# A change to a kernel

A Trainium2 kernel in raw Bass. Each change is traced through the code before it is run; then its result is given, and at the end why.

## The inputs

From the reference program:

~~~python
kernel_name = 'mk_audio_tower_d4_tok_audfeat256_r4_a73a1d'
~~~

The reference program's inputs, by name, type and shape:

~~~text
x: float32 [16, 250, 64]
L0_tok_W_qry: float32 [64, 64]
L0_tok_W_key: float32 [64, 64]
L0_tok_v: float32 [64]
L0_tok_b: float32 [64]
L0_attn_in_proj_w: float32 [256, 64]
L0_attn_conv_w: float32 [128, 4]
L0_attn_conv_b: float32 [128]
L0_attn_x_proj_w: float32 [48, 128]
L0_attn_dt_proj_w: float32 [128, 16]
L0_attn_dt_proj_b: float32 [128]
L0_attn_A_log: float32 [128, 16]
L0_attn_D: float32 [128]
L0_attn_conv_w_b: float32 [128, 4]
L0_attn_conv_b_b: float32 [128]
L0_attn_x_proj_w_b: float32 [48, 128]
L0_attn_dt_proj_w_b: float32 [128, 16]
L0_attn_dt_proj_b_b: float32 [128]
L0_attn_A_b_log: float32 [128, 16]
L0_attn_D_b: float32 [128]
L0_attn_out_proj_w: float32 [64, 128]
L0_ffn_W_gat: float32 [64, 16]
L0_ffn_att_src: float32 [4, 4]
L0_ffn_att_dst: float32 [4, 4]
L0_ffn_b_gat: float32 [16]
L0_ffn_ln_gamma: float32 [16]
L0_ffn_ln_beta: float32 [16]
L0_ffn_W1: float32 [4, 64, 128]
L0_ffn_b1: float32 [4, 128]
L0_ffn_W2: float32 [4, 128, 64]
L0_ffn_b2: float32 [4, 64]
L0_ffn_edge_index: int32 [2, 262144]
L1_attn_time_w: float32 [512]
L1_attn_time_mix_k: float32 [1, 1, 64]
L1_attn_time_mix_v: float32 [1, 1, 64]
L1_attn_time_mix_r: float32 [1, 1, 64]
L1_attn_Wk: float32 [64, 64]
L1_attn_Wv: float32 [64, 64]
L1_attn_Wr: float32 [64, 64]
L1_attn_Wo: float32 [64, 64]
L1_ffn_Wq_pk: float32 [64, 512]
L1_ffn_pk_keys: float32 [2, 64, 8, 32]
L1_ffn_Wq: float32 [64, 512]
L1_ffn_keys_table: float32 [32768, 64]
L1_ffn_values_table: float32 [32768, 64]
L1_ffn_Wo: float32 [512, 64]
L2_attn_W_ih_0: float32 [256, 64]
L2_attn_W_hh_0: float32 [256, 256]
L2_attn_b_ih_0: float32 [256]
L2_attn_b_hh_0: float32 [256]
L2_attn_W_ih_1: float32 [256, 256]
L2_attn_W_hh_1: float32 [256, 256]
L2_attn_b_ih_1: float32 [256]
L2_attn_b_hh_1: float32 [256]
L2_attn_fc_w: float32 [64, 256]
L2_attn_fc_b: float32 [64]
L2_ffn_Wg: float32 [64, 8]
L2_ffn_bg: float32 [8]
L2_ffn_bias: float32 [8]
L2_ffn_W1: float32 [8, 64, 128]
L2_ffn_b1: float32 [8, 128]
L2_ffn_W2: float32 [8, 128, 64]
L2_ffn_b2: float32 [8, 64]
L3_attn_Wq: float32 [64, 512]
L3_attn_Wk: float32 [64, 512]
L3_attn_Wv: float32 [64, 512]
L3_attn_Wo: float32 [512, 64]
L3_ffn_Wr: float32 [64, 8]
L3_ffn_br: float32 [8]
L3_ffn_ln_g: float32 [8, 64]
L3_ffn_ln_b: float32 [8, 64]
L3_ffn_W1: float32 [8, 64, 256]
L3_ffn_b1: float32 [8, 256]
L3_ffn_W2: float32 [8, 256, 64]
L3_ffn_b2: float32 [8, 64]
~~~

## The kernel

This version passes the check below. Parts that the changes do not touch are left out, as marked.

~~~python
from contextlib import ExitStack
import concourse.bass as bass
from concourse import mybir
F32 = mybir.dt.float32
BF16 = mybir.dt.bfloat16
I32 = mybir.dt.int32
U32 = mybir.dt.uint32
ALU = mybir.AluOpType
ACT = mybir.ActivationFunctionType
AX = mybir.AxisListType
RMAX = bass.bass_isa.ReduceOp.max
P = 128
B = 16
# ... lines 14 to 19 left out
NT = N // TP
GT = 4
NG = NT // GT
GC = GT * TP
BANK = 512
# ... lines 25 to 33 left out
    def sb(self, name, shape, dt=F32):
        return self.ctx.enter_context(self.nc.sbuf_tensor(f"{self.name}_{name}", shape, dt))
    def ps(self, name, shape, dt=F32):
        return self.ctx.enter_context(self.nc.psum_tensor(f"{self.name}_{name}", shape, dt))
    def sem(self, name):
        return self.nc.alloc_semaphore(f"{self.name}_{name}")
    def block(self):
        return self.ctx.enter_context(self.nc.Block())
class Steps:
    def __init__(self, eng, sem, base=0):
        self.eng, self.sem, self.base, self.n = eng, sem, base, 0
    def done(self, ins):
        self.n += 1
        ins.then_inc(self.sem, 1)
    def then(self, ins):
        self.done(ins)
        self.eng.wait_ge(self.sem, self.base + self.n)
def bc(ap, shape):
    return ap.to_broadcast(shape)
def pool_windows(nc, g, A):
    HB = B // 2
    COLS = HB * T
    with Stage(nc, "pw") as s:
# ... lines 57 to 66 left out
        shifted, raised, done, steps_v = s.sem("shifted"), s.sem("raised"), s.sem("done"), s.sem("steps_v")
# ... lines 68 to 106 left out
        def _(act):
# ... lines 108 to 111 left out
            for w in range(WIN):
                act.wait_ge(summed, w + 1)
                nc.scalar.activation(work[:, w % 2], work[:, w % 2], ACT.Tanh, bias=bias[:]).then_inc(squashed, 1)
# ... lines 115 to 120 left out
            for bank in range(4):
                act.wait_ge(turned, bank + 1)
                for half in range(2):
                    dst = g.h[:, 32 // 2 * half + 4 * bank:32 // 2 * half + 4 * bank + 4, :]
                    src = proj[0:TP, bank, :].rearrange("p (t h c) -> p t h c", t=4, h=2)[:, :, half, :]
                    nc.scalar.copy(dst, src)
        @block.vector
        def _(dve):
            st = Steps(dve, steps_v)
# ... lines 130 to 147 left out
            for w in range(WIN):
                nc.vector.tensor_tensor(score[:, w], score[:, w], top[:], ALU.subtract).then_inc(shifted, 1)
# ... lines 150 to 161 left out
def normalise(nc, g, name, src=None, kept=None):
    with Stage(nc, name) as s:
        src = g.h if src is None else src
        xc = s.sb("xc", [TP, NT, C]) if kept is None else kept
# ... lines 166 to 169 left out
        ready, turned = s.sem("ready"), s.sem("turned")
        block = s.block()
        @block.vector
        def _(dve):
            st = Steps(dve, steps)
# ... lines 175 to 177 left out
            st.then(nc.vector.tensor_tensor(xc[:], src[:], bc(mean[:].unsqueeze(2), wide), ALU.subtract))
# ... lines 179 to 183 left out
            nc.vector.tensor_tensor(xc[:], xc[:], bc(mean[:].unsqueeze(2), wide), ALU.mult).then_inc(ready, 1)
# ... lines 185 to 192 left out
        def _(pe):
            pe.wait_ge(ready, 1)
# ... lines 195 to 199 left out
def choose_two(nc, s, dve, act_in, act_out, st, logits, gate, experts):
    shape = [TP, NT, experts]
    order, eq = s.sb("order", [TP, experts]), s.sb("eq", shape)
    first, second, left = s.sb("first", shape), s.sb("second", shape), s.sb("left", shape)
# ... lines 204 to 207 left out
    def dve_part():
        for e in range(experts):
            st.done(nc.vector.memset(order[:, e:e + 1], float(experts - e)))
        for n, (src, chosen) in enumerate(((logits, first), (left, second))):
# ... lines 212 to 216 left out
            if n == 0:
                st.then(nc.vector.scalar_tensor_tensor(out=left[:], in0=first[:], scalar=-3e38, in1=logits[:],
                                                       op0=ALU.mult, op1=ALU.add))
        nc.vector.tensor_tensor(diff[:], best[:, 1], best[:, 0], ALU.subtract).then_inc(act_in, 1)
# ... lines 221 to 228 left out
def route(nc, g, name, wg_src, biases, gate, experts):
    with Stage(nc, name) as s:
        wg, more = s.sb("wg", [C + 1, experts]), s.sb("more", [C + 1, experts])
        logits = s.sb("logits", [TP, NT, experts])
        bank = s.ps("bank", [TP, BANK])
        loads, steps = s.sem("loads"), s.sem("steps")
        w_ready, logits_ready, diff_ready, exp_ready = (s.sem(n) for n in ("w_ready", "logits_ready", "diff_ready", "exp_ready"))
        st = Steps(nc.vector, steps)
# ... lines 237 to 244 left out
        def _(pe):
            pe.wait_ge(loads, 16 * (1 + len(biases)))
            pe.wait_ge(w_ready, 1)
            for j in range(NT):
                ins = nc.tensor.matmul(bank[:, experts * j:experts * j + experts], g.xT[:, TP * j:TP * j + TP], wg[:],
# ... lines 250 to 256 left out
        def _(dve):
# ... lines 258 to 263 left out
            st.then(nc.vector.tensor_copy(logits[:].rearrange("p j e -> p (j e)"), bank[:, 0:NT * experts]))
            dve_part()
def run_experts(nc, g, name, gate, w1, w2, b2_src, experts, chunks, func, loads_first=()):
    K = experts * chunks
    W = experts * C
    with Stage(nc, name) as s:
# ... lines 270 to 274 left out
        loads, ready, raised, squashed = (s.sem(n) for n in ("loads", "ready", "raised", "squashed"))
# ... lines 276 to 283 left out
        def _(pe):
            pe.wait_ge(ready, 1)
            pe.wait_ge(loads, 16 * (1 + len(loads_first)))
            with pe.Fori(0, NG) as n:
                for k in range(K + 1):
                    if k < K:
                        if k >= 4:
                            pe.wait_ge(squashed, K * n + k - 3)
                        nc.tensor.matmul(up[:, k % 4, 0:GC], w1[:, P * k:P * k + P], g.xT[:, bass.ds(GC * n, GC)],
                                         start=True, stop=True).then_inc(raised, 1)
                    if k == 1:
                        pe.wait_ge(taken, n + 1)
                        for t in range(GT):
                            nc.tensor.matmul(down[:, t, 0:W], ones[:], b2[:], start=True, stop=False,
                                             skip_group_check=True)
                    if k:
# ... lines 300 to 302 left out
                        for t in range(GT):
                            ins = nc.tensor.matmul(down[:, t, C * e:C * e + C], hidden[:, c % 4, TP * t:TP * t + TP],
                                                   w2[:, c, :], start=False, stop=(c == K - 1), skip_group_check=True)
                        ins.then_inc(used, 1)
        @block.scalar
        def _(act):
            with act.Fori(0, NG) as n:
# ... lines 310 to 315 left out
        def _(dve):
            dve.sem_inc(taken, 1)
            nc.vector.memset(ones[:], 1.0).then_inc(ready, 1)
            with dve.Fori(0, NG) as n:
                dve.wait_ge(used, K * n + K)
                nc.vector.tensor_tensor(gated[:], down[:, :, 0:W].rearrange("p t (e c) -> p t e c", c=C),
                                        bc(gate[:, bass.ds(GT * n, GT), :].unsqueeze(3), [TP, GT, experts, C]),
# ... lines 323 to 327 left out
                part = g.h[:, bass.ds(GT * n, GT), :]
                nc.vector.tensor_tensor(part, part, summed[:], ALU.add).then_inc(added, 1)
                dve.wait_ge(added, n + 1)
def mamba(nc, g, A):
    DI, DS, DR, DC = 128, 16, 16, 4
    PAD = DC - 1
    HB = B // 2
    HN = HB * T
    QC = 2 * T
    with Stage(nc, "ma") as s:
# ... lines 338 to 351 left out
        rest = decay[0:96, 0].rearrange("p b t -> p (b t)")
        banks = s.ps("banks", [P, 8, BANK])
        loads, cleared, picked = s.sem("loads"), s.sem("cleared"), s.sem("picked")
        projected, evacuated, relued, split = s.sem("projected"), s.sem("evacuated"), s.sem("relued"), s.sem("split")
# ... lines 356 to 380 left out
        def _(pe):
# ... lines 382 to 389 left out
            for d in range(2):
# ... lines 391 to 406 left out
                pe.wait_ge(split, 2 * d + 2)
                for half in range(2):
                    with pe.Fori(0, DS) as n:
                        k = (2 * d + half) * DS + n
                        for row, free, ready in ((0, driven, b_ready), (DS, weighted, c_ready)):
# ... lines 412 to 416 left out
                            ins.then_inc(ready, 1)
# ... lines 418 to 424 left out
        def _(act):
            st = Steps(act, steps_a)
# ... lines 427 to 439 left out
            for d in range(2):
# ... lines 441 to 459 left out
                for half in range(2):
                    with act.Fori(0, DS // 2) as n2:
                        for b in range(2):
                            k = (2 * d + half) * DS + 2 * n2 + b
                            act.wait_ge(scanned, k + 1)
                            nc.scalar.activation(decay[:, b], delta[:, HB * half:HB * half + HB, :], ACT.Exp,
                                                 scale=a_log[:, d, bass.ds(2 * n2 + b, 1)]).then_inc(decay_ready, 1)
        @block.gpsimd
        def _(pool):
# ... lines 469 to 474 left out
            for d in range(2):
                pool.wait_ge(acc_ready, d + 1)
                for half in range(2):
                    part = acc[:, HB * half:HB * half + HB, :]
                    with pool.Fori(0, DS // 2) as n2:
                        for b in range(2):
# ... lines 481 to 483 left out
                            nc.gpsimd.tensor_tensor(part, part, state[:, b], ALU.add).then_inc(added, 1)
        @block.vector
        def _(dve):
            st = Steps(dve, steps_v)
# ... lines 488 to 492 left out
            for d in range(2):
# ... lines 494 to 509 left out
                for half in range(2):
                    dve.wait_ge(evacuated, done + 16 + 4 * half + 4)
                    cols = slice(HN * half, HN * half + HN)
                    if half or d:
                        dve.wait_ge(split, 2 * d + half)
                    rest4 = rest.rearrange("p (c n) -> p c n", c=4)
                    mine = bc_parts[:, cols].rearrange("p (c n) -> p c n", c=4)
                    st.then(nc.vector.tensor_tensor(rest4, banks[0:96, 4 * half:4 * half + 4, 0:QC], mine, ALU.subtract))
                    st.done(nc.vector.tensor_copy(bc_parts[32:64, cols], rest[32:64, :]))
                    st.then(nc.vector.tensor_copy(low[64:96, :], rest[64:96, :]))
                    nc.vector.tensor_tensor(bc_parts[64:96, cols], rest[64:96, :], low[64:96, :],
                                            ALU.subtract).then_inc(split, 1)
# ... lines 522 to 526 left out
                for half in range(2):
                    part = du[:, HB * half:HB * half + HB, :].rearrange("p (c b) t -> p c (b t)", b=2)
                    with dve.Fori(0, DS // 2) as n2:
                        for b in range(2):
# ... lines 531 to 536 left out
                            nc.vector.tensor_tensor(now4, banks[:, 0:4, 0:QC], part, ALU.mult).then_inc(driven, 1)
# ... lines 538 to 554 left out
            for q in range(4):
                dve.wait_ge(out_ready, q + 1)
                part = g.h[:, 8 * q:8 * q + 8, :]
                nc.vector.tensor_tensor(part, part, banks[0:TP, q, :].rearrange("p (j c) -> p j c", j=8), ALU.add)
def graph_experts(nc, g, A):
    E, HEADS, TOPS = 4, 4, 16
# ... lines 561 to 563 left out
    V = F + HEADS
# ... lines 565 to 567 left out
    with Stage(nc, "ge") as s:
        gate = s.sb("gate", [TP, NT, E])
        w1, w2 = s.sb("w1", [C + 1, E * P]), s.sb("w2", [P, E, C])
# ... lines 571 to 577 left out
        run_experts(nc, g, "gx", gate, w1, w2, A["L0_ffn_b2"], E, 1, ACT.Gelu,
                    ((w1[0:C, :], A["L0_ffn_W1"]), (w1[C:C + 1, :], A["L0_ffn_b1"]), (w2[:], A["L0_ffn_W2"])))
def make_tables(nc, g, A, s, nodes, own, keys, turns, E, HEADS, F, V, COLS, HIGH, ROUND):
# ... lines 581 to 632 left out
    def _(dve):
        st = Steps(dve, steps_v)
# ... lines 635 to 641 left out
        st.then(nc.vector.scalar_tensor_tensor(out=leaky[:], in0=leaky[:], scalar=0.2, in1=leaky[:], op0=ALU.mult, op1=ALU.max))
        dve.wait_ge(reduced, 1)
        st.then(nc.vector.tensor_tensor(bound[:], dst_score, bc(topmost[0:TP, :].unsqueeze(1), [TP, NT, HEADS]), ALU.add))
        st.then(nc.vector.scalar_tensor_tensor(out=bound[:], in0=bound[:], scalar=0.2, in1=bound[:], op0=ALU.mult, op1=ALU.max))
        st.then(nc.vector.scalar_tensor_tensor(out=dst_rows[0:TP, :, HEADS:], in0=bound[:], scalar=-HIGH, in1=leaky[:],
                                               op0=ALU.add, op1=ALU.max))
        nc.vector.tensor_tensor(own[:, :, F:V], leaky[:], dst_rows[0:TP, :, HEADS:], ALU.subtract).then_inc(own_in, 1)
# ... lines 649 to 652 left out
        st.then(nc.vector.tensor_scalar(tile[:], dst[:], float(TP // 2), 1.0 / TP, ALU.subtract, ALU.mult))
        st.then(nc.vector.tensor_scalar(tile[:], tile[:], ROUND, None, ALU.add))
        st.then(nc.vector.tensor_scalar(tile[:], tile[:], ROUND, None, ALU.subtract))
        st.then(nc.vector.scalar_tensor_tensor(out=keys[:], in0=tile[:], scalar=float(P - TP), in1=dst[:], op0=ALU.mult,
                                               op1=ALU.add))
        st.then(nc.vector.tensor_scalar(src[:], src[:], float(N - 1), 1.0, ALU.min, ALU.add))
        st.then(nc.vector.scalar_tensor_tensor(out=keys[:], in0=keys[:], scalar=4096.0, in1=src[:], op0=ALU.mult, op1=ALU.add))
# ... lines 660 to 671 left out
def walk_edges(nc, g, A, s, own, keys, turns, gate, E, HEADS, F, V, G):
# ... lines 673 to 684 left out
    total = s.sb("total", [TP, NT, V])
# ... lines 686 to 696 left out
    st_end = Steps(nc.vector, steps_end)
# ... lines 698 to 706 left out
    def _(pool):
        nc.gpsimd.iota(ramp_i[:], pattern=[[1, P]], base=0, channel_multiplier=0).then_inc(consts, 1)
        with pool.Fori(0, turns_of(pool)) as i:
            for b in range(2):
# ... lines 711 to 713 left out
                for k in range(G):
                    for rows, at, table in ((src_rows, src_at, g.src_table), (dst_rows, dst_at, g.dst_table)):
                        nc.gpsimd.indirect_dma_start(
                            out=rows[:, b, k, :], out_offset=None, in_=table,
                            in_offset=bass.IndirectOffsetOnAxis(ap=at[:, b, k:k + 1], axis=0)).then_inc(gathered[b], 16)
    @block.scalar
    def _(act):
        with act.Fori(0, turns_of(act)) as i:
# ... lines 722 to 729 left out
    def _(pe):
        pe.wait_ge(consts, 3)
        for q in range(2):
            nc.tensor.matmul(sums[:, q, 0:W], zeros[:, 0:TP], zeros[:, 0:W], start=True, stop=False,
                             skip_group_check=True)
        with pe.Fori(0, turns_of(pe)) as i:
            for b in range(2):
                pe.wait_ge(spread_ready, 2 * i + b + 1)
                for k in range(G):
                    for q in range(2):
                        half = spread[:, b, k, NT // 2 * q:NT // 2 * q + NT // 2, :].rearrange("p j v -> p (j v)")
                        ins = nc.tensor.matmul(sums[:, q, 0:W], row_hot[:, b, k, :], half, start=False, stop=False,
                                               skip_group_check=True)
                ins.then_inc(summed, 1)
    @block.vector
    def _(dve):
        st = Steps(dve, steps_v)
# ... lines 747 to 752 left out
        def pick(turn, b, st):
# ... lines 754 to 767 left out
        def spread_out(turn, b, st):
            dve.wait_ge(gathered[b], 256 * (turn + 1))
# ... lines 770 to 772 left out
            nc.vector.tensor_tensor(score[:], score[:], dst_rows[:, b, :, HEADS:], ALU.subtract).then_inc(score_in, 1)
            dve.wait_ge(summed, 2 * turn + b + 1)
# ... lines 775 to 778 left out
            dve.wait_ge(score_out, 2 * turn + b + 1)
# ... lines 780 to 786 left out
            dve.wait_ge(spread_ready, 2 * turn + b + 1)
# ... lines 788 to 791 left out
        with dve.Fori(0, count) as i:
            st = Steps(dve, steps_v, first + 2 * (PICK + SPREAD) * i)
# ... lines 794 to 797 left out
        st = st_end
        dve.wait_ge(summed, 2 * count + 2)
        for q in range(2):
            part = slice(NT // 2 * q, NT // 2 * q + NT // 2)
            st.done(nc.vector.tensor_tensor(total[:, part], sums[:, q, 0:W].rearrange("p (j v) -> p j v", v=V),
                                            own[:, part], ALU.add))
        dve.wait_ge(steps_end, st.n)
        den = total[:, :, F:V]
        st.then(nc.vector.tensor_scalar(den, den, 1e-16, None, ALU.add))
        st.then(nc.vector.reciprocal(den, den))
        agg = total[:, :, 0:F]
# ... lines 809 to 815 left out
        st.then(nc.vector.tensor_tensor(agg, agg, bc(mean[:].unsqueeze(2), wide), ALU.subtract))
# ... lines 817 to 827 left out
def rwkv(nc, g, A):
    with Stage(nc, "rw") as s:
        mix, rest = s.sb("mix", [C, 3]), s.sb("rest", [C, 3])
# ... lines 831 to 846 left out
        def _(sp):
# ... lines 848 to 851 left out
            for far in range(2):
                for n, name in enumerate(("time_curve", "time_steps")):
                    curve = A[name]
                    window = bass.AP(tensor=curve.tensor, offset=curve.shape[0] - 2 * TP - TP * far,
# ... lines 856 to 858 left out
        def _(dve):
            st = Steps(dve, steps_v)
# ... lines 861 to 863 left out
            st.then(nc.vector.tensor_scalar(rest[:], mix[:], -1.0, 1.0, ALU.mult, ALU.add))
            for n in range(3):
                st.then(nc.vector.tensor_scalar(mixed[:, n], x, mix[:, n:n + 1], None, ALU.mult))
                nc.vector.scalar_tensor_tensor(out=mixed[:, n, :, 1:T], in0=x[:, :, 0:T - 1], scalar=rest[:, n:n + 1],
# ... lines 868 to 886 left out
            for q in range(4):
                dve.wait_ge(out_ready, q + 1)
                part = g.h[:, 8 * q:8 * q + 8, :]
                nc.vector.tensor_tensor(part, part, banks[0:TP, q, :].rearrange("p (j c) -> p j c", j=8), ALU.add)
# ... lines 891 to 901 left out
        def _(pe):
# ... lines 903 to 914 left out
            for src, tri, bank, waits in ((k, steps, 0, ((k_ready, 1), (r_ready, 1))), (kv, decay, 4, ((kv_ready, 1),))):
# ... lines 916 to 918 left out
                for half in range(2):
                    for q in range(2):
                        out = banks[0:TP, bank + 2 * half + q, :]
# ... lines 922 to 937 left out
def memory_attention(nc, g, A):
    HEADS, D, KEYS, TOP = 8, C, 64, 16
# ... lines 940 to 945 left out
    with Stage(nc, "me") as s:
# ... lines 947 to 953 left out
        place, left = s.sb("place", [TP, 2, TOP], U32), s.sb("left", [TP, KEYS])
# ... lines 955 to 959 left out
        total = s.sb("total", [TP, 2, HEADS])
# ... lines 961 to 987 left out
        def _(pool):
            nc.gpsimd.iota(ramp_i[:], pattern=[[1, CAND]], base=0, channel_multiplier=0).then_inc(ramp_ready, 1)
            pool.wait_ge(mask_zero, 1)
            for n, start in enumerate((0, TP + TP)):
                part = mask[:, start:start + TP]
                nc.gpsimd.affine_select(out=part, in_=part, compare_op=ALU.is_ge, fill=-3e38, base=0,
                                        pattern=[[-1, TP]], channel_multiplier=1).then_inc(mask_ready, 1)
                pool.wait_ge(mask_ready, n + 1)
            with pool.Fori(0, B) as b:
                for e in range(2):
                    for head in range(HEADS):
                        unit = 2 * HEADS * b + HEADS * e + head
                        buf = head % 2
# ... lines 1001 to 1003 left out
                        for k in range(TOP):
                            nc.gpsimd.indirect_dma_start(
                                out=rows[:, buf, k, :], out_offset=None, in_=table,
                                in_offset=bass.IndirectOffsetOnAxis(ap=row[:, e, head, k:k + 1], axis=0)) \
                                .then_inc(gathered[buf], 16)
        @block.vector
        def _(dve):
            def tile_of(b, e):
                return 2 * b + e
            def choose(j, e, head, st):
                if head == 0:
                    dve.wait_ge(sims_ready, j + 1)
                for p in range(2):
# ... lines 1017 to 1022 left out
                    st.then(nc.vector.match_replace(out=left[:], in_to_replace=vals[:, 0:8], in_values=mine,
                                                    imm_value=-3e38))
                    dve.sem_inc(waited_v, 1)
                    st.then(nc.vector.max(out=vals[:, 8:16], in_=left[:]))
                    dve.sem_inc(waited_v, 1)
                    st.then(nc.vector.max_index(out=place[:, p, 8:16], in_max=vals[:, 8:16], in_values=left[:]))
# ... lines 1029 to 1057 left out
            def weigh(j, e, head, st):
                unit = HEADS * j + head
                buf = head % 2
                w = weight[:, e, head]
                dve.wait_ge(exp_ready, unit + 1)
                st.then(nc.vector.reciprocal(total[:, e, head:head + 1], total[:, e, head:head + 1]))
                st.then(nc.vector.tensor_scalar(w, w, total[:, e, head:head + 1], None, ALU.mult))
                dve.wait_ge(gathered[buf], 256 * (HEADS // 2 * j + head // 2 + 1))
                st.then(nc.vector.tensor_tensor(rows[:, buf], rows[:, buf], bc(w.unsqueeze(2), [TP, TOP, 2 * D]),
# ... lines 1067 to 1069 left out
                nc.vector.tensor_reduce(kv[:, :, e, head, :], rows[:, buf].rearrange("p k (n d) -> p n d k", n=2),
# ... lines 1071 to 1082 left out
            def add_out(b):
                dve.wait_ge(out_ready, b + 1)
                part = g.h[:, bass.ds(2 * b, 2), :]
                nc.vector.tensor_tensor(part, part, out[0:TP, 0:2 * C].rearrange("p (j c) -> p j c", j=2),
# ... lines 1087 to 1108 left out
            st = Steps(dve, steps_v)
# ... lines 1110 to 1114 left out
            with dve.Fori(1, B - 1) as b:
                loop = Steps(dve, steps_l, BODY_STEPS * (b - 1))
# ... lines 1117 to 1126 left out
        def _(act):
            def stage_x(j, buf):
                nc.scalar.copy(x[:, buf, :], g.xT[0:C, bass.ds(TP * j, TP)]).then_inc(x_ready, 1)
            def weights(j, e, head):
                act.wait_ge(chosen, HEADS * j + head + 1)
                nc.scalar.activation(weight[:, e, head], final[:, e, head], ACT.Exp, bias=lowest[:, e, head:head + 1],
                                     accum_out=total[:, e, head:head + 1]).then_inc(exp_ready, 1)
            def attend(b, head):
# ... lines 1135 to 1137 left out
                for i, cols in enumerate((slice(0, TP), slice(TP, SEEN))):
                    nc.scalar.activation(mine[:, cols], mine[:, cols], ACT.Exp, bias=neg[:, head % 2, i:i + 1],
                                         accum_out=norm[:, head % 2, i:i + 1]).then_inc(raised, 1)
                act.wait_ge(inverted, n + 1)
                for i, cols in enumerate((slice(0, TP), slice(TP, SEEN))):
                    nc.scalar.activation(mine[:, cols], mine[:, cols], ACT.Copy,
# ... lines 1144 to 1148 left out
            def body(b, attending=True, more=True):
# ... lines 1150 to 1154 left out
                for bank in range(2):
                    act.wait_ge(q_done, 2 * b + bank + 1)
                    nc.scalar.mul(q[:, 2 * bank:2 * bank + 2].rearrange("p h t -> p (h t)"), qbank[:, bank, 0:2 * T],
# ... lines 1158 to 1171 left out
            with act.Fori(1, B - 1) as b:
# ... lines 1173 to 1176 left out
        @block.tensor
        def _(pe):
            def find(j, buf):
                pe.wait_ge(x_ready, j + 1)
                pe.wait_ge(row_ready, HEADS * j)
                for p in range(2):
                    ins = nc.tensor.matmul(sims[0:TP, p, :], x[:, buf, :], wsim[:, p, :], start=True, stop=True)
                ins.then_inc(sims_ready, 1)
            def attend_scores(b, head):
                n = HEADS * b + head
                if head == 0:
                    pe.wait_ge(k_ready, 3 * b + 3)
                    pe.wait_ge(q_ready, 2 * b + 2)
                pe.wait_ge(lowered, n)
                r = slice(D * (head % 2), D * (head % 2) + D)
                nc.tensor.matmul(score[0:TP, 0:TP], q[r, head // 2, 0:TP], kT[r, head // 2, 0:TP], start=True, stop=True)
                nc.tensor.matmul(score[0:TP, TP:SEEN], q[r, head // 2, TP:T], kT[r, head // 2, :], start=True,
                                 stop=True).then_inc(scored, 1)
            def attend_rest(b, head):
                n = HEADS * b + head
                pe.wait_ge(normed, 2 * n + 2)
                pe.wait_ge(p_ready, n)
                probs = seen[:, head % 2]
                for i in range(3):
                    ins = nc.tensor.transpose(turned[0:TP, TP * i:TP * i + TP], probs[:, TP * i:TP * i + TP],
                                              g.ident[0:TP, 0:TP])
                ins.then_inc(p_turned, 1)
                pe.wait_ge(p_ready, n + 1)
                pe.wait_ge(o_ready, n)
                nc.tensor.matmul(outT[0:D, 0:T], v[:, 0, head], pT[:, head % 2, 0:T], start=True, stop=False,
                                 skip_group_check=True)
                nc.tensor.matmul(outT[0:D, TP:T], v[:, 1, head], pT[:, head % 2, T:SEEN], start=False, stop=True,
                                 skip_group_check=True).then_inc(o_done, 1)
                pe.wait_ge(o_ready, n + 1)
                if head == 0:
                    pe.wait_ge(added, b)
                for i in range(2):
                    ins = nc.tensor.matmul(out[0:TP, C * i:C * i + C], oT[:, head % 2, TP * i:TP * i + TP], wo[:, head],
                                           start=(head == 0 and i == 0), stop=(head == HEADS - 1),
                                           skip_group_check=True)
                if head == HEADS - 1:
                    ins.then_inc(out_ready, 1)
            def attend(b):
                for head in range(HEADS):
                    attend_scores(b, head)
                    if head:
                        attend_rest(b, head - 1)
                attend_rest(b, HEADS - 1)
            def body(b, attending=True, more=True):
                find(2 * b + 1, 1)
                if attending:
                    attend(b - 1)
                pe.wait_ge(q_ready, 2 * b)
                for pair in range(PAIRS):
                    ins = nc.tensor.matmul(qbank[:, pair // 2, T * (pair % 2):T * (pair % 2) + T],
                                           wq[:, P * pair:P * pair + P], x[:].rearrange("c e t -> c (e t)"),
                                           start=True, stop=True)
                    if pair % 2:
                        ins.then_inc(q_done, 1)
                if more:
                    find(2 * b + 2, 0)
                for e, dst in enumerate((turned, outT)):
                    pe.wait_ge(weighed, 2 + HEADS * (2 * b + e + 1))
                    for pair in range(PAIRS):
                        ins = nc.tensor.transpose(dst[:, TP * pair:TP * pair + TP],
                                                  kv[:, 0, e, 2 * pair:2 * pair + 2, :].rearrange("p h d -> p (h d)"),
                                                  g.ident[0:TP, 0:TP])
                    ins.then_inc(k_turned, 1)
            pe.wait_ge(loads, 16 * 4)
            for n in range(2 * HEADS):
                ins = nc.tensor.matmul(sims[0:C, n // HEADS, KEYS * (n % HEADS):KEYS * (n % HEADS) + KEYS], wpkT[:, n],
                                       keysT[:, n], start=True, stop=True)
            ins.then_inc(folded, 1)
            pe.wait_ge(folded, 2)
            find(0, 0)
            body(0, attending=False)
            with pe.Fori(1, B - 1) as b:
                body(b)
            body(B - 1, more=False)
            attend(B - 1)
# ... lines 1257 to 1262 stand in the diff
        bi1, more1 = s.sb("bi1", [1, HID]), s.sb("more1", [1, HID])
# ... lines 1264 to 1273 stand in the diff
        def _(sp):
            for dst, name in ((wi0[0:C, :], "W_ih_0"), (wi0[C:C + 1, :], "b_ih_0"), (more0[C:C + 1, :], "b_hh_0"),
                              (wh0[:], "W_hh_0"), (wi1[:], "W_ih_1"), (wh1[:], "W_hh_1"), (bi1[:], "b_ih_1"),
                              (more1[:], "b_hh_1"), (fc[:], "fc_w"), (fc_b[:], "fc_b")):
                sp.dma_start(dst, A["L2_attn_" + name]).then_inc(loads, 16)
        @block.vector
        def _(dve):
            dve.wait_ge(loads, 16 * 10)
# ... lines 1282 to 1287 stand in the diff
                nc.vector.tensor_tensor(part, part, final[:, q, :].rearrange("p (j c) -> p j c", j=8), ALU.add)
        @block.tensor
        def _(pe):
            def columns(bank, m, t=None):
                cols = bank[:, S * B * m:S * B * m + S * B]
                return cols if t is None else cols[:, B * t:B * t + B]
            def input0(c, buf):
                for m in range(KC):
                    ins = nc.tensor.matmul(columns(sum0[:, buf], m), wi0[:, P * m:P * m + P], x[:, bass.ds(S * c, S), :],
                                           start=(m == 0), stop=False, skip_group_check=True)
                return ins
            def input1(c, buf):
                pe.wait_ge(tanh0, S * c + S)
                for m in range(KC):
                    nc.tensor.matmul(columns(sum1[:, buf], m), bi1[:, P * m:P * m + P], ones[:], start=(m == 0),
                                     stop=False, skip_group_check=True)
                    for k in range(KC):
                        ins = nc.tensor.matmul(columns(sum1[:, buf], m), wi1[:, k, P * m:P * m + P],
# ... lines 1306 to 1336 stand in the diff
            with pe.Fori(1, CHUNKS // 2 - 1) as i:
                turn(2 * i, 0)
                turn(2 * i + 1, 1)
            turn(CHUNKS - 2, 0)
            turn(CHUNKS - 1, 1, more=False)
            turn(CHUNKS, 0, has0=False)
            pe.wait_ge(tanh1, T)
            for j in range(NT):
                out = final[:, j // 8, C * (j % 8):C * (j % 8) + C]
                nc.tensor.matmul(out, ones[:, 0:TP], fc_b[:], start=True, stop=False)
                for k in range(KC):
                    ins = nc.tensor.matmul(out, h1[:, k, j // 2, TP * (j % 2):TP * (j % 2) + TP], fc[:, k],
                                           start=False, stop=(k == KC - 1))
                if j % 8 == 7:
                    ins.then_inc(out_ready, 1)
        @block.scalar
        def _(act):
            def turn(c, buf, has0=True, has1=True):
                for t in range(S):
# ... lines 1356 to 1369 stand in the diff
                turn(2 * i, 0)
                turn(2 * i + 1, 1)
            turn(CHUNKS, 0, has0=False)
def experts(nc, g, A):
    E, HID = 8, 128
    with Stage(nc, "ex") as s:
        gate = s.sb("gate", [TP, NT, E])
        w1, w2 = s.sb("w1", [C + 1, E * HID]), s.sb("w2", [HID, E, C])
        route(nc, g, "er", A["L2_ffn_Wg"], (A["L2_ffn_bg"], A["L2_ffn_bias"]), gate, E)
        run_experts(nc, g, "ee", gate, w1, w2, A["L2_ffn_b2"], E, 1, ACT.Relu,
                    ((w1[0:C, :], A["L2_ffn_W1"]), (w1[C:C + 1, :], A["L2_ffn_b1"]), (w2[:], A["L2_ffn_W2"])))
def sigmoid_attention(nc, g, A):
    HEADS, F = 8, C
    SCALE = float(F) ** 0.5
    PER = 2 * HEADS
    with Stage(nc, "sa") as s:
        wqT, wkT, wvT = (s.sb(n, [F, HEADS, C]) for n in ("wqT", "wkT", "wvT"))
        wo = s.sb("wo", [F, HEADS, C])
        wqk, wvo = s.sb("wqk", [C, HEADS, C]), s.sb("wvo", [C, HEADS, C])
        x = s.sb("x", [2 * C, 2, T])
        v, q = s.sb("v", [TP, 2, 2, HEADS * C]), s.sb("q", [2 * C, 2, HEADS // 2, T])
        probs = s.sb("probs", [TP, 2, 2, T])
        banks = s.ps("banks", [P, 8, BANK])
        loads, folded, folded_out = s.sem("loads"), s.sem("folded"), s.sem("folded_out")
        x_ready, v_done, v_ready = s.sem("x_ready"), s.sem("v_done"), s.sem("v_ready")
        q_done, q_ready, scored, squashed = s.sem("q_done"), s.sem("q_ready"), s.sem("scored"), s.sem("squashed")
        weighted, added = s.sem("weighted"), s.sem("added")
        block = s.block()
        @block.sync
        def _(sp):
            for dst, name in ((wqT, "Wq"), (wkT, "Wk"), (wvT, "Wv"), (wo, "Wo")):
                sp.dma_start(dst[:], A["L3_attn_" + name]).then_inc(loads, 16)
        @block.tensor
        def _(pe):
            pe.wait_ge(loads, 16 * 4)
            for n, (a, b) in enumerate(((wqT, wkT), (wvT, wo))):
                for head in range(HEADS):
                    ins = nc.tensor.matmul(banks[0:C, n, C * head:C * head + C], a[:, head], b[:, head],
                                           start=True, stop=True)
                ins.then_inc(folded, 1)
            def project(b, buf):
                pe.wait_ge(x_ready, 2 * b + 2)
                pe.wait_ge(v_ready, b + 1)
                for half in range(2):
                    ins = nc.tensor.matmul(banks[0:TP, half, :], x[0:C, buf, TP * half:TP * half + TP],
                                           wvo[:].rearrange("c h o -> c (h o)"), start=True, stop=True)
                ins.then_inc(v_done, 1)
                for pair in range(HEADS // 2):
                    pe.wait_ge(q_ready, 4 * b + pair + 1)
                    nc.tensor.matmul(banks[:, 2 + pair % 2, 0:T],
                                     wqk[:, 2 * pair:2 * pair + 2].rearrange("c h o -> c (h o)"),
                                     x[0:C, buf, :], start=True, stop=True).then_inc(q_done, 1)
            def attend(b, buf, more):
                for head in range(HEADS + 1):
                    if head < HEADS:
                        if head % 2 == 0:
                            pe.wait_ge(q_ready, 4 * b + head // 2 + 3)
                        pe.wait_ge(squashed, 8 * b + head + 1)
                        rows = slice(C * (head % 2), C * (head % 2) + C)
                        for half in range(2):
                            ins = nc.tensor.matmul(banks[0:TP, 4 + head % 2, T * half:T * half + T],
                                                   x[rows, buf, TP * half:TP * half + TP], q[rows, buf, head // 2],
                                                   start=True, stop=True)
                        ins.then_inc(scored, 1)
                    if head:
                        hd = head - 1
                        if hd == 0:
                            pe.wait_ge(v_ready, b + 2)
                            pe.wait_ge(added, b + 1)
                        pe.wait_ge(squashed, 8 * b + hd + 3)
                        for tile in range(2):
                            for u in range(2):
                                ins = nc.tensor.matmul(
                                    banks[0:TP, 6, C * tile:C * tile + C],
                                    probs[:, hd % 2, u, TP * tile:TP * tile + TP], v[:, buf, u, C * hd:C * hd + C],
                                    start=(hd == 0 and tile == 0 and u == 0), stop=(hd == HEADS - 1 and u == 1),
                                    skip_group_check=True)
                        ins.then_inc(weighted, 1)
                    if head == 1 and more:
                        project(b + 1, 1 - buf)
            pe.wait_ge(folded_out, 2)
            project(0, 0)
            with pe.Fori(0, B // 2 - 1) as i:
# ... lines 1453 to 1457 left out
        def _(act):
            act.sem_inc(squashed, 2)
            with act.Fori(0, B) as b:
# ... lines 1461 to 1467 left out
        def _(dve):
# ... lines 1469 to 1476 left out
            def load(b, buf):
                for e in range(2):
                    nc.vector.tensor_copy(x[C * e:C * e + C, buf, :], g.xT[0:C, bass.ds(T * b, T)]).then_inc(x_ready, 1)
            def take(b, buf):
                dve.wait_ge(v_done, b + 1)
                nc.vector.tensor_copy(v[:, buf], banks[0:TP, 0:2, :]).then_inc(v_ready, 1)
                for pair in range(HEADS // 2):
                    dve.wait_ge(q_done, 4 * b + pair + 1)
                    nc.vector.tensor_copy(q[:, buf, pair, :], banks[:, 2 + pair % 2, 0:T]).then_inc(q_ready, 1)
            def add(b):
                dve.wait_ge(weighted, 8 * b + 8 + 2)
                part = g.h[:, bass.ds(2 * b, 2), :]
                nc.vector.scalar_tensor_tensor(out=part, in0=banks[0:TP, 6, 0:2 * C].rearrange("p (j c) -> p j c", j=2),
                                               scalar=0.0, in1=part, op0=ALU.max, op1=ALU.add).then_inc(added, 1)
            load(0, 0)
            take(0, 0)
            with dve.Fori(0, B // 2 - 1) as i:
# ... lines 1494 to 1503 left out
def routed_experts(nc, g, A):
    E, HID = 8, 256
    with Stage(nc, "re") as s:
        gate = s.sb("gate", [TP, NT, E])
        w1, w2 = s.sb("w1", [C + 1, E * HID]), s.sb("w2", [P, 2 * E, C])
# ... lines 1509 to 1512 left out
        with Stage(nc, "rf") as f:
            plain, b1 = f.sb("plain", [C, E, HID]), f.sb("b1", [C + 1, E * HID])
# ... lines 1515 to 1523 left out
            def _(pe):
                pe.wait_ge(loads, 16 * 4)
                for e in range(E):
                    nc.tensor.matmul(bias[:, e // 2, HID * (e % 2):HID * (e % 2) + HID], shift[:, e:e + 1],
                                     plain[:, e], start=True, stop=True).then_inc(shifted, 1)
            @block.vector
            def _(dve):
                dve.wait_ge(loads, 16 * 4)
                for e in range(E):
                    nc.vector.tensor_scalar(w1[0:C, HID * e:HID * e + HID], plain[:, e], gain[:, e:e + 1], None, ALU.mult)
                dve.wait_ge(shifted, E)
                nc.vector.tensor_tensor(w1[C:C + 1, :], bias[:].rearrange("p q n -> p (q n)"), b1[C:C + 1, :], ALU.add)
        run_experts(nc, g, "ru", gate, w1, w2, A["L3_ffn_b2"], E, 2, ACT.Gelu, ((w2[:], A["L3_ffn_W2"]),))
# ... lines 1537 to 1598 left out
    after = np.zeros(TP, np.float32)
# ... lines 1600 to 1633 left out
~~~

## The check

Each version is built for the chip and then run in the instruction-level simulator with its race detector on. The run must end, and the outputs must be finite and agree with the reference within bounds. A version can fail by a data race, a semaphore race, a deadlock, NaN or inf, wrong values, a read of memory that it has not written, or a refusal by the build. The simulator fills memory that was never written with NaN and refuses most reads of bytes that still belong to an earlier tile.

## Change 1, to the kernel above

~~~diff
--- before.py
+++ after.py
@@ -1257,6 +1257,7 @@
 def rnn(nc, g, A):
     HID, KC, S = 256, 2, 11
     CHUNKS = T // S
+    PARTS = 3
     with Stage(nc, "rc") as s:
         wi0, more0 = s.sb("wi0", [C + 1, HID]), s.sb("more0", [C + 1, HID])
         wh0, wi1, wh1 = (s.sb(n, [P, KC, HID]) for n in ("wh0", "wi1", "wh1"))
@@ -1264,10 +1265,16 @@
         fc, fc_b, ones = s.sb("fc", [P, KC, C]), s.sb("fc_b", [1, C]), s.sb("ones", [1, S * B])
         h0 = s.sb("h0", [P, 2, KC, S, B])
         h1 = s.sb("h1", [P, KC, B, T])
+        w0, w1 = (s.sb(n, [P, PARTS, KC, HID], BF16) for n in ("w0", "w1"))
+        w_rest = s.sb("w_rest", [P, KC, HID])
+        a0, a1 = (s.sb(n, [P, 2, PARTS, KC, B], BF16) for n in ("a0", "a1"))
+        rest0, rest1 = s.sb("rest0", [P, KC, B]), s.sb("rest1", [P, KC, B])
         sum0, sum1 = s.ps("sum0", [P, 2, BANK]), s.ps("sum1", [P, 2, BANK])
         final = s.ps("final", [TP, 4, BANK])
         loads, ready = s.sem("loads"), s.sem("ready")
         summed0, summed1, tanh0, tanh1, out_ready = (s.sem(n) for n in ("summed0", "summed1", "tanh0", "tanh1", "out_ready"))
+        lead0, lead1, left0, left1 = (s.sem(n) for n in ("lead0", "lead1", "left0", "left1"))
+        split0, split1, steps_w = s.sem("split0"), s.sem("split1"), s.sem("steps_w")
         block = s.block()
         x = g.xT[:].rearrange("c (b t) -> c t b", b=B)
         @block.sync
@@ -1282,6 +1289,38 @@
             nc.vector.memset(ones[:], 1.0).then_inc(ready, 1)
             nc.vector.tensor_tensor(wi0[C:C + 1, :], wi0[C:C + 1, :], more0[C:C + 1, :], ALU.add).then_inc(ready, 1)
             nc.vector.tensor_tensor(bi1[:], bi1[:], more1[:], ALU.add).then_inc(ready, 1)
+            st = Steps(dve, steps_w)
+            for w, parts in ((wh0, w0), (wh1, w1)):
+                st.then(nc.vector.tensor_copy(parts[:, 0], w[:]))
+                st.then(nc.vector.tensor_tensor(w_rest[:], w[:], parts[:, 0], ALU.subtract))
+                st.then(nc.vector.tensor_copy(parts[:, 1], w_rest[:]))
+                nc.vector.tensor_tensor(parts[:, 2], w_rest[:], parts[:, 1], ALU.subtract).then_inc(ready, 1)
+                dve.wait_ge(ready, 4 if w is wh0 else 5)
+            def split(h, parts, rest, n, tanh, lead, left, done):
+                dve.wait_ge(tanh, n + 1)
+                nc.vector.tensor_copy(parts[:, 0], h).then_inc(lead, 1)
+                dve.wait_ge(lead, n + 1)
+                nc.vector.tensor_tensor(rest[:], h, parts[:, 0], ALU.subtract).then_inc(left, 1)
+                dve.wait_ge(left, n + 1)
+                nc.vector.tensor_copy(parts[:, 1], rest[:]).then_inc(done, 1)
+                dve.wait_ge(done, 2 * n + 1)
+                nc.vector.tensor_tensor(parts[:, 2], rest[:], parts[:, 1], ALU.subtract).then_inc(done, 1)
+                dve.wait_ge(done, 2 * n + 2)
+            def turn(c, buf, has0=True, has1=True):
+                for t in range(S):
+                    if has0:
+                        split(h0[:, buf, :, t], a0[:, (S * buf + t) % 2], rest0, S * c + t, tanh0, lead0,
+                              left0, split0)
+                    if has1:
+                        n = S * (c - 1) + t
+                        split(h1[:, :, :, bass.ds(n, 1)].rearrange("p m b o -> p m (b o)"),
+                              a1[:, (S * (1 - buf) + t) % 2], rest1, n, tanh1, lead1, left1, split1)
+            turn(0, 0, has1=False)
+            turn(1, 1)
+            with dve.Fori(1, CHUNKS // 2) as i:
+                turn(2 * i, 0)
+                turn(2 * i + 1, 1)
+            turn(CHUNKS, 0, has0=False)
             for q in range(4):
                 dve.wait_ge(out_ready, q + 1)
                 part = g.h[:, 8 * q:8 * q + 8, :]
@@ -1306,31 +1345,34 @@
                                                h0[:, buf, k].rearrange("p s b -> p (s b)"), start=False, stop=False,
                                                skip_group_check=True)
                 return ins
-            def step(bank, w, t, last):
-                for m in range(KC):
-                    for k in range(KC):
-                        ins = nc.tensor.matmul(columns(bank, m, t), w[:, k, P * m:P * m + P], last(k), start=False,
-                                               stop=(k == KC - 1), skip_group_check=True)
+            def step(bank, w, t, parts, n, lead, split):
+                pe.wait_ge(lead, n)
+                for part in range(PARTS):
+                    if part:
+                        pe.wait_ge(split, 2 * n - 2 + part)
+                    for m in range(KC):
+                        for k in range(KC):
+                            for w_part in range(PARTS - part):
+                                ins = nc.tensor.matmul(columns(bank, m, t), w[:, w_part, k, P * m:P * m + P],
+                                                       parts[:, part, k], start=False, stop=(part == PARTS - 1),
+                                                       skip_group_check=True)
                 return ins
             def turn(c, buf, has0=True, has1=True, start0=False, start1=False, more=True):
                 for t in range(S):
                     if has0 and not (start0 and t == 0):
-                        pe.wait_ge(tanh0, S * c + t)
-                        prev = (buf, t - 1) if t else (1 - buf, S - 1)
-                        step(sum0[:, buf], wh0, t, lambda k: h0[:, prev[0], k, prev[1]]).then_inc(summed0, 1)
+                        step(sum0[:, buf], w0, t, a0[:, (S * buf + t + 1) % 2], S * c + t, lead0,
+                             split0).then_inc(summed0, 1)
                     if has1:
                         if t == 0:
                             ins = input1(c - 1, 1 - buf)
                             if start1:
                                 ins.then_inc(summed1, 1)
                         if not (start1 and t == 0):
-                            pe.wait_ge(tanh1, S * (c - 1) + t)
-                            step(sum1[:, 1 - buf], wh1, t,
-                                 lambda k: h1[:, k, :, bass.ds(S * (c - 1) + t - 1, 1)]
-                                 .rearrange("p b o -> p (b o)")).then_inc(summed1, 1)
+                            step(sum1[:, 1 - buf], w1, t, a1[:, (S * (1 - buf) + t + 1) % 2], S * (c - 1) + t,
+                                 lead1, split1).then_inc(summed1, 1)
                     if t == S // 2 and has0 and more:
                         input0(c + 1, 1 - buf)
-            pe.wait_ge(ready, 3)
+            pe.wait_ge(ready, 5)
             input0(0, 0).then_inc(summed0, 1)
             turn(0, 0, has1=False, start0=True)
             turn(1, 1, start1=True)
@@ -1356,14 +1398,13 @@
                     cols = slice(B * t, B * t + B)
                     if has0:
                         act.wait_ge(summed0, S * c + t + 1)
-                        nc.scalar.activation(h0[:, buf, :, t], sum0[:, buf, 0:KC * S * B].rearrange(
-                            "p (m n) -> p m n", m=KC)[:, :, cols], ACT.Tanh).then_inc(tanh0, 1)
+                        total = sum0[:, buf, 0:KC * S * B].rearrange("p (m n) -> p m n", m=KC)[:, :, cols]
+                        nc.scalar.activation(h0[:, buf, :, t], total, ACT.Tanh).then_inc(tanh0, 1)
                     if has1:
                         act.wait_ge(summed1, S * (c - 1) + t + 1)
-                        nc.scalar.activation(
-                            h1[:, :, :, bass.ds(S * (c - 1) + t, 1)].rearrange("p m b o -> p m (b o)"),
-                            sum1[:, 1 - buf, 0:KC * S * B].rearrange("p (m n) -> p m n", m=KC)[:, :, cols],
-                            ACT.Tanh).then_inc(tanh1, 1)
+                        total = sum1[:, 1 - buf, 0:KC * S * B].rearrange("p (m n) -> p m n", m=KC)[:, :, cols]
+                        nc.scalar.activation(h1[:, :, :, bass.ds(S * (c - 1) + t, 1)]
+                                             .rearrange("p m b o -> p m (b o)"), total, ACT.Tanh).then_inc(tanh1, 1)
             turn(0, 0, has1=False)
             turn(1, 1)
             with act.Fori(1, CHUNKS // 2) as i:
~~~

### Trace

**Step 1. The hunks in order.**
- `PARTS = 3` is a new constant.
- New SBUF: `w0`, `w1` (BF16, `[P, 3, 2, 256]`), `w_rest` (`[P, 2, 256]`), `a0`, `a1` (BF16, `[P, 2, 3, 2, B]`), `rest0`, `rest1`. New semaphores: `lead0/1`, `left0/1`, `split0/1`, `steps_w`. PSUM stays at 2 + 2 + 4 banks.
- Vector: splits `wh0`, `wh1` into three BF16 parts, raises `ready` to 5, then splits each new h inside a chunk loop.
- Tensor: `step` takes parts, `n`, `lead`, `split`. The `tanh0`/`tanh1` waits and the fp32 reads of `h0`/`h1` are gone from it. `pe.wait_ge(ready, 5)` replaces 3.
- Scalar: only rewritten with a name `total`.

**Step 2. Space and names.** Per partition, `w0` and `w1` take 3·2·256·2 = 3072 bytes each, `w_rest` 2048, `a0`/`a1` 384 each, and `rest0`/`rest1` 128 each, which is 9216 bytes. `T` stands in a left-out line, so the total cannot be formed, but the stage's other buffers are mostly 2 KiB or less beside `h1`. The seven extra semaphores go against the 256 on the core, of which some are reserved. How they are returned is left out. Nothing printed shows either limit reached.

**Step 3. Weight split.** Can `ready` be met by the wrong increments? The memset, the `wi0` add and the `bi1` add give 3 in any completion order. For `wh0`, `st.then` waits `steps_w` 1, 2, 3, so each same-engine read follows its producer. The third part increments `ready`, and `dve.wait_ge(ready, 4)` needs all four. `w_rest` is rewritten for `wh1` only after that wait, and after `steps_w` 4. The second pass ends at 5. Tensor waits 5, so all parts and the three earlier writes are complete. DMA loads reach tensor through the vector's `loads` wait of 160, placed before every increment of `ready`. Closed.

**Step 4. Operands.** `h0[:, buf, :, t]` is `[P, KC, B]`, as are `parts[:, 0]` and `rest[:]`. The `h1` view with `bass.ds(n, 1)` has the shape that the scalar engine already writes. All inputs start at partition 0, so the vector engine's rule about two SBUF inputs in different quadrants is not touched. The subtract reads fp32 and BF16. The Trainium skill states fp32 internal compute with streams converted on load, so mixed inputs are sound. The matmul has a `[128, 128]` BF16 stationary and a `[128, 16]` BF16 moving operand, both BF16, into fp32 PSUM. Every output is 16 columns within 352 of a 512-column bank. Legal.

**Step 5. Slots of `a0` and `a1`.** Does the reader get the state of step n−1? S = 11 is odd, so for n = 11c + t with `buf` = c mod 2, the writer's slot `(S * buf + t) % 2` equals n mod 2.
- c=0, t=0: slot 0. Reader at t=1: (0+1+1)%2 = 0. Right.
- c=0, t=10 (n=10): slot 0. Reader c=1, t=0 (n=11): (11+0+1)%2 = 0. Right.
- c=2, t=0 (n=22): slot 0. Its reader at t=1 uses (0+2)%2 = 0. Right.

For `a1` the same holds with `1 - buf` as the parity of c−1: n=10 is written in turn(1,1) at t=10 to slot (0+10)%2 = 0. In turn(2,0) at t=0, n=11, the reader's slot is (11+0+1)%2 = 0. Agreed.

**Step 6. Semaphore values.** `split` for n raises `lead` to n+1, `left` to n+1 and `done` to 2n+1, then 2n+2. `step` n waits `lead >= n`, then 2n−1 for part 1 and 2n for part 2. With n=1 these are 1, 1, 2, exactly those of split 0. With n=11 they are 11, 21, 22, those of split 10. The second `done` increment is issued after `dve.wait_ge(done, 2 * n + 1)`, so the two increments of one split are ordered. Are splits n and n+1 ordered too? Split n+1 starts with `tanh >= n + 2`, which follows `summed` n+2, the last matmul of step n+1, which came after tensor waited `split >= 2n+2`. Ordered.

**Step 7. Overwrites.** The last subtract in `split` has `dve.wait_ge(done, 2 * n + 2)` behind it before split n+1 writes `rest`. The chain of step 6 covers it too: the old reader of `rest` raised `done` to 2n+2 before `tanh` could reach n+2. The interposed other-layer split uses separate `rest` and parts.

Split n+2 rewrites the slot of n, which `step` n+1 reads. Split n+2 waits tanh n+2, after step n+2's last matmul. The skill says matmuls start and complete in program order, so step n+1 has finished reading.

`h0` in chunk c+2 overwrites what split n read. Both reads by the vector precede `done` 2n+1, long satisfied. `input1` of that chunk, also reading `h0`, was issued earlier on tensor than the step that releases the overwrite. Closed.

**Step 8. The removed `tanh` waits and PSUM banks.** Formerly step n waited `tanh0 >= n`, keeping the scalar read of column t−1 apart from tensor's write to the same bank. Now `lead >= n` stands there, and the lead copy itself waited `tanh >= n`. It is stronger. At t=5 `input0(c + 1, 1 - buf)` starts a bank whose last reader was tanh of chunk c−1, t=10, finished before step n=11c. `input1` retains `pe.wait_ge(tanh0, S * c + S)`. Its target bank of `sum1` was last read two chunks back, and later steps on the other bank already waited `lead1` beyond that. `final` is still guarded by `tanh1 >= T`.

**Step 9. Accumulation.** `start=(m == 0)` in `input0` clears the bank once, and later columns overwrite then add. `step` uses `start=False` throughout, so 6 part products × 2 k add to each column. No second `start` falls in the bank until its chunk is consumed. In the first chunk t=0 has no step, and `input0(0, 0).then_inc(summed0, 1)` supplies 1. For layer 1 `start1` does likewise.

**Step 10. Deadlock.** Tensor per t: step0 n, at t=0 `input1`, then step1 m = n−11. Scalar: tanh0 n, tanh1 m. Vector: split0 n, split1 m. Step0 n needs split0 n−1, one t back on vector. Step1 m needs split1 m−1, also one t back. Vector's split0 n needs tanh0 n, which needs only step0 n. No backward edge.

Trips: vector runs turn 0, turn 1, `Fori(1, CHUNKS // 2)`, then `turn(CHUNKS, 0, has0=False)`, the same as scalar. Tensor covers the same chunks with the last pair peeled. In the last turn, split1 ends at n=T−1 and needs tanh1 = T, which scalar supplies; `out_ready` follows.

**Step 11. Values.** Are the parts enough? Three BF16 parts carry about 24 bits. `for w_part in range(PARTS - part)` keeps the pairs with index sum at most 2, so the dropped terms are of order 2^-24 or smaller, near fp32 rounding. The rest is exact in fp32 as h minus its BF16 rounding. No NaN source: every part is written before its `lead`/`split` increment.

**Step 12. Weighing.** No fault stands. The riskiest new access is the last subtract in `split` reading `rest` and `parts[:, 1]`. It is closed by `dve.wait_ge(done, 2 * n + 2)`, and also by `pe.wait_ge(split, 2 * n - 2 + part)` feeding back through `summed` and `tanh`. What remains open is space, semaphore and register allocation in unseen lines. The forecast is a pass.

Verdict before the run: it passes the check (chance of passing: 88 in 100).

### Result

The version passed the check.

## Why change 1 passed

A near version failed with a data race:

~~~text
PsumBankConflict: PSUM bank conflict (core 0): PE WRITE(rc_sum0) and the earlier Activation READ(rc_sum0) both use PSUM bank 0, partitions 0-31, and nothing orders them: the earlier instruction is Activation instruction #1478 and engine PE is only synchronized with Activation instructions through #1477.
Prior Instruction I-14188 : ACT Activation out=[dt.float32@rc_h0_set:[[704, 128], [176, 2], [1, 16]]] in=[dt.float32@rc_sum0_set:[[1024, 128], [176, 2], [1, 16]], 0, 1, 0] func=ActivationFunctionType.Tanh  update:S[rc_tanh0]++1
[cut]
~~~

From that version to this one:

~~~diff
--- before.py
+++ after.py
@@ -1297,6 +1297,8 @@
                 nc.vector.tensor_tensor(parts[:, 2], w_rest[:], parts[:, 1], ALU.subtract).then_inc(ready, 1)
                 dve.wait_ge(ready, 4 if w is wh0 else 5)
-            def split(h, parts, rest, n, tanh, left, done):
+            def split(h, parts, rest, n, tanh, lead, left, done):
                 dve.wait_ge(tanh, n + 1)
+                nc.vector.tensor_copy(parts[:, 0], h).then_inc(lead, 1)
+                dve.wait_ge(lead, n + 1)
                 nc.vector.tensor_tensor(rest[:], h, parts[:, 0], ALU.subtract).then_inc(left, 1)
                 dve.wait_ge(left, n + 1)
@@ -1308,9 +1310,10 @@
                 for t in range(S):
                     if has0:
-                        split(h0[:, buf, :, t], a0[:, (S * buf + t) % 2], rest0, S * c + t, tanh0, left0, split0)
+                        split(h0[:, buf, :, t], a0[:, (S * buf + t) % 2], rest0, S * c + t, tanh0, lead0,
+                              left0, split0)
                     if has1:
                         n = S * (c - 1) + t
                         split(h1[:, :, :, bass.ds(n, 1)].rearrange("p m b o -> p m (b o)"),
-                              a1[:, (S * (1 - buf) + t) % 2], rest1, n, tanh1, left1, split1)
+                              a1[:, (S * (1 - buf) + t) % 2], rest1, n, tanh1, lead1, left1, split1)
             turn(0, 0, has1=False)
             turn(1, 1)
@@ -1397,10 +1400,8 @@
                         act.wait_ge(summed0, S * c + t + 1)
                         total = sum0[:, buf, 0:KC * S * B].rearrange("p (m n) -> p m n", m=KC)[:, :, cols]
-                        nc.scalar.activation(a0[:, (S * buf + t) % 2, 0], total, ACT.Tanh).then_inc(lead0, 1)
                         nc.scalar.activation(h0[:, buf, :, t], total, ACT.Tanh).then_inc(tanh0, 1)
                     if has1:
                         act.wait_ge(summed1, S * (c - 1) + t + 1)
                         total = sum1[:, 1 - buf, 0:KC * S * B].rearrange("p (m n) -> p m n", m=KC)[:, :, cols]
-                        nc.scalar.activation(a1[:, (S * (1 - buf) + t) % 2, 0], total, ACT.Tanh).then_inc(lead1, 1)
                         nc.scalar.activation(h1[:, :, :, bass.ds(S * (c - 1) + t, 1)]
                                              .rearrange("p m b o -> p m (b o)"), total, ACT.Tanh).then_inc(tanh1, 1)
~~~

The rule is in the PSUM skill page and the message: PE may not write a bank and quadrant while the scalar engine reads it. `step` writes columns of `sum0` after `pe.wait_ge(lead, n)` alone, so `lead` must imply that the scalar engine's last read of that bank has ended.

Here the vector engine raises `lead`. In `split`, `dve.wait_ge(tanh, n + 1)` stands before `nc.vector.tensor_copy(parts[:, 0], h).then_inc(lead, 1)`. The Tanh into `h0` is the only scalar read of a column, and it raises `tanh0`. So `lead` at n means tanh n−1 has completed, and the next step's write follows it.

The near version raised `lead0` from a first activation into `a0`, then read `total` again for `h0`. Before the matmuls of part 0, PE waited only for the first. The message fits: Activation #1478, writing `rc_h0` and raising `rc_tanh0`, reads `rc_sum0`, and PE is synchronized "through #1477", likely the `lead0` activation. The vector copy replaces that activation and restores the order. `lead1` and `sum1` have the same form; the message names only `sum0`.

On a chip. No chip run of this version is shown, and a pass in the simulator leaves that open.

The trace in hindsight. The forecast was right. Step 8 decided it: "the lead copy itself waited `tanh >= n`", which is the order that the near version lacked. Step 12 ranked another access, the last subtract in `split`, as riskiest.

Step 7's "Split n+2 waits tanh n+2" holds when read as the Tanh of step n+2: `dve.wait_ge(tanh, n + 1)` waits there for the count n+3, which follows `summed` n+3, the last matmul of step n+2.

The pass settles the doubts left open in steps 2 and 12 over space, semaphores and registers. Step 2 rested there on left-out lines.

To carry over. When a PE wait on the scalar engine's semaphore is replaced by a wait on another engine's or an earlier instruction's, check that the new increment comes after the last scalar read of the PSUM bank that PE writes next.
